# A change to a kernel

A Trainium2 kernel in Tile. Each change is traced through the code before it is run; then its result is given, and at the end why.

## The inputs

The reference program's inputs, by name, type and shape:

~~~text
x: float32 [1, 256, 512]
ctx_1024: float32 [1, 25088, 512]
L0_xattn_Wq: float32 [128, 512]
L0_xattn_bq: float32 [128]
L0_xattn_Wk: float32 [128, 512]
L0_xattn_bk: float32 [128]
L0_xattn_Wv: float32 [512, 512]
L0_xattn_bv: float32 [512]
L0_attn_W_kv_down: float32 [512, 128]
L0_attn_W_k_up: float32 [128, 512]
L0_attn_W_v_up: float32 [128, 512]
L0_attn_W_q: float32 [512, 512]
L0_attn_W_q_rope: float32 [512, 32]
L0_attn_W_k_rope: float32 [128, 32]
L0_attn_W_o: float32 [512, 512]
L0_ffn_gate_w: float32 [8, 512]
L0_ffn_wg: float32 [8, 512, 128]
L0_ffn_wu: float32 [8, 512, 128]
L0_ffn_wd: float32 [8, 128, 512]
~~~

## The kernel

This version passes the check below.

~~~python
import math
from contextlib import ExitStack
import numpy as np
import concourse.bass as bass
import concourse.tile as tile
from concourse import mybir
from concourse.masks import make_identity
from concourse._compat import with_exitstack
F32 = mybir.dt.float32
F32R = mybir.dt.float32r
BF16 = mybir.dt.bfloat16
AF = mybir.ActivationFunctionType
ALU = mybir.AluOpType
AX = mybir.AxisListType
PSUM = bass.MemoryType.PSUM
DRAM = bass.MemoryType.DRAM
P = 128
T = 256
D = 512
KD = D // P
NKEY = 25088
CK = 512
NCH = NKEY // CK
NT = CK // P
E = 8
NH = 16
LAG = 2
MASKED = -3.0e38
def in_order(tc):
    last = {}
    why = mybir.DependencyInfo(mybir.DependencyClass.NoSync, mybir.DependencyReason.DATA)
    for i in list(tc.nc.cur_bb.bb.instructions):
        if i.engine not in (mybir.EngineType.PE, mybir.EngineType.Activation, mybir.EngineType.DVE):
            continue
        if i.engine in last:
            tc.add_manual_dep(i, last[i.engine], why, reason="in_order")
        last[i.engine] = i.name
@with_exitstack
def body(ctx, tc, a, out, nch=NCH):
    nc = tc.nc
    mm = nc.tensor.matmul
    copy, vcopy, tt2 = nc.scalar.copy, nc.vector.tensor_copy, nc.vector.tensor_tensor
    sb = ctx.enter_context(tc.tile_pool(name="sb", bufs=1))
    psum = ctx.enter_context(tc.tile_pool(name="psum", bufs=1, space=PSUM))
    dram = ctx.enter_context(tc.tile_pool(name="dram", bufs=1, space=DRAM))
    def f(t):
        return t.bitcast(F32)
    def split(hi, lo, src):
        copy(hi, src)
        tt2(lo, src, f(hi), ALU.subtract)
    def mm3(ps, ahi, alo, bhi, blo, first, last):
        mm(ps, lhsT=ahi, rhs=bhi, start=first, stop=False)
        mm(ps, lhsT=ahi, rhs=blo, start=False, stop=False)
        mm(ps, lhsT=alo, rhs=bhi, start=False, stop=last)
    def pair(name, shape, tag=None, bufs=1):
        return [sb.tile(shape, F32R, tag=f"{tag or name}{i}", name=f"{name}_{i}", bufs=bufs) for i in range(2)]
    def bank(name):
        return psum.tile([P, D], F32, tag="b", name=name, bufs=6)
    def tmp(name):
        return sb.tile([P, D], F32, tag="tmp", name=name, bufs=2)
    def toks(t):
        return slice(t * P, (t + 1) * P)
    ident = sb.tile([P, P], F32, name="ident")
    make_identity(nc, ident)
    half = sb.tile([P, 1], F32, name="half")
    nc.gpsimd.memset(half, -0.5)
    ones = sb.tile([P, 1], F32, name="ones")
    nc.gpsimd.memset(ones, 1.0)
    x_sb = [sb.tile([P, D], F32, tag=f"x{t}", name=f"x_sb{t}") for t in range(2)]
    bq = sb.tile([P, 1], F32, name="bq")
    bk = sb.tile([P, 1], F32, name="bk")
    bv = sb.tile([P, D], F32, name="bv")
    rows = sb.tile([P, 2], F32, name="rows")
    zacc = sb.tile([P, 2, T], F32, name="zacc")
    nc.vector.memset(zacc, 0.0)
    wv = pair("wv", [P, KD * D], "wvo")
    plain = {"wkvd": D, "wqr": 4 * 64, "wkr": 64, "wku": D, "wvu": D, "wq2": KD * D, "gate": KD * E}
    pw = {n: sb.tile([P, w], F32, name=n) for n, w in plain.items()}
    trig = sb.tile([64, T], F32, name="trig")
    spill = {n: dram.tile([P, 2 * w], F32, name=f"sp_{n}") for n, w in (("wo", KD * D), ("gu", E * 2 * D), ("dn", E * D))}
    todo = [("wv", at, None, at) for at in range(0, KD * D, D)]
    todo += [("gu", at, 2 * D, at // (2 * D) * 4 * D + at % (2 * D)) for at in range(0, E * 2 * D, D)]
    todo += [("dn", at, D, 2 * at) for at in range(0, E * D, D)]
    todo += [("wo", at, KD * D, at) for at in range(0, KD * D, D)]
    mask = sb.tile([P, P], F32, name="mask")
    nc.gpsimd.memset(mask, 0.0)
    nc.gpsimd.affine_select(out=mask, in_=mask, compare_op=ALU.is_ge, fill=MASKED, base=0, pattern=[[-1, P]],
                            channel_multiplier=1)
    identr = sb.tile([P, P], F32R, name="identr")
    vcopy(identr, ident)
    iota8 = sb.tile([P, E], F32, name="iota8")
    nc.gpsimd.iota(iota8, pattern=[[1, E]], base=-E, channel_multiplier=0, allow_small_or_imprecise_dtypes=True)
    def layernorm(xn, x, tag):
        s6 = sb.tile([P, nc.vector.BN_STATS_DIM], F32, tag="s6", name=f"s6{tag}", bufs=2)
        mv = sb.tile([P, 2], F32, tag="mv", name=f"mv{tag}", bufs=2)
        rs = sb.tile([P, 1], F32, tag="rs", name=f"rs{tag}", bufs=2)
        nc.vector.bn_stats(s6, x)
        nc.vector.bn_aggr(mv, s6)
        nc.vector.tensor_scalar(rs, mv[:, 1:2], 1e-5, None, ALU.add)
        nc.gpsimd.tensor_tensor(rs, rs, half, ALU.pow)
        nc.vector.tensor_scalar(xn, x, mv[:, 0:1], rs, ALU.subtract, ALU.mult)
    def transposed(ps, src):
        for j in range(KD):
            nc.tensor.transpose(ps[:, toks(j)], src[:, toks(j)], ident)
        return ps.rearrange("p (j t) -> p j t", j=KD)
    rT, rN, sT, sN, kp, zz = {}, {}, {}, {}, {}, {}
    def load_T(c, cut=1):
        rT[c] = sb.tile([P, KD, CK], F32, tag="rT", name=f"rT{c}", bufs=2)
        for j in range(0, KD, KD // cut):
            s = slice(j, j + KD // cut)
            nc.sync.dma_start(rT[c][:, s, :], a["ctxT"][c, :, s, :])
    def load_N(c):
        rN[c] = sb.tile([P, NT, D], F32, tag="rN", name=f"rN{c}", bufs=2)
        nc.sync.dma_start(rN[c], a["ctxN"][c])
    def split_T(c, cut=1):
        sT[c] = [sb.tile([P, KD, CK], F32R, tag=f"T{i}", name=f"T{i}_{c}", bufs=2 - i) for i in range(2)]
        r = rT.pop(c)
        for j in range(0, KD, KD // cut):
            s = slice(j, j + KD // cut)
            split(sT[c][0][:, s, :], sT[c][1][:, s, :], r[:, s, :])
    def split_N(c):
        sN[c] = pair(f"N{c}", [P, NT, D], "N", 2)
        split(*sN[c], rN.pop(c))
    def kp_mm(c):
        th, tl = sT.pop(c)
        kp[c] = ps = bank(f"kp_ps{c}")
        for j in range(KD):
            mm3(ps, wk[0][:, toks(j)], wk[1][:, toks(j)], th[:, j, :], tl[:, j, :], j == 0, j == KD - 1)
    def kp_out(c):
        ps, kp[c] = kp[c], pair(f"kp{c}", [P, CK], "kp", 2)
        nc.scalar.activation(kp[c][0], ps, AF.Identity, bias=bk)
        nc.vector.scalar_tensor_tensor(kp[c][1], ps, bk, f(kp[c][0]), ALU.add, ALU.subtract)
    def scores(c, p):
        ps = bank(f"sc{c}_{p}").rearrange("p (i t) -> p i t", i=2)
        for i in range(2):
            t = toks(2 * p + i)
            mm3(ps[:, i, :], kp[c][0][:, t], kp[c][1][:, t], qp[0], qp[1], True, True)
        z = sb.tile([P, 2, T], F32, tag="z", name=f"z{c}_{p}", bufs=2)
        nc.scalar.activation(z, ps, AF.Sigmoid, scale=1.0 / math.sqrt(128.0))
        zz[c, p] = pair(f"z{c}_{p}", [P, 2, T], "z", 2 * LAG)
        tt2(zacc, zacc, z, ALU.add)
        split(*zz[c, p], z)
    def av(c, t, q):
        zh, zl = zz[c, t // 2]
        nh, nl = sN[c]
        mm3(acc[q], zh[:, t % 2, toks(q)], zl[:, t % 2, toks(q)], nh[:, t, :], nl[:, t, :],
            c == 0 and t == 0, c == nch - 1 and t == NT - 1)
    def prepare(n):
        for _ in range(min(n, len(todo))):
            name, at, apart, to = todo.pop(0)
            r = sb.tile([P, D], F32, tag="wr", name=f"r_{name}{at}", bufs=2)
            nc.sync.dma_start(r, a[name][:, at:at + D])
            if name == "wv":
                split(wv[0][:, at:at + D], wv[1][:, at:at + D], r)
                continue
            hl = pair(f"w_{name}{at}", [P, D], "w", 2)
            split(*hl, r)
            for i in range(2):
                nc.sync.dma_start(spill[name][:, to + i * apart:to + i * apart + D], f(hl[i]))
    def load_split(n, tag):
        r = sb.tile([P, D], F32, tag="wr", name=f"{n}_r", bufs=2)
        nc.sync.dma_start(r, a[n])
        return r, pair(n, [P, D], tag)
    for t in range(2):
        nc.sync.dma_start(x_sb[t], a["x"][:, t, :])
    wk_r, wk = load_split("wk", "wk")
    load_T(0, 4)
    wq_r, wq = load_split("wq", "at")
    nc.sync.dma_start(bq, a["bq"])
    nc.sync.dma_start(bk, a["bk"])
    load_N(0)
    load_T(1)
    load_N(1)
    nc.sync.dma_start(bv, a["bv"])
    acc = [psum.tile([P, D], F32, tag=f"acc{q}", name=f"acc{q}") for q in range(2)]
    xh, xl = pair("xa", [P, KD, T], "oh")
    xn = [tmp(f"xa{tt}") for tt in range(2)]
    for tt in range(2):
        layernorm(xn[tt], x_sb[tt], f"a{tt}")
    split(*wk, wk_r)
    split_T(0, 4)
    kp_mm(0)
    for tt in range(2):
        split(xh[:, :, toks(tt)], xl[:, :, toks(tt)], transposed(bank(f"xa_ps{tt}"), xn[tt]))
    split(*wq, wq_r)
    qp = pair("qp", [P, T])
    ps = bank("qp_ps")[:, :T]
    for j in range(KD):
        mm3(ps, wq[0][:, toks(j)], wq[1][:, toks(j)], xh[:, j, :], xl[:, j, :], j == 0, j == KD - 1)
    nc.scalar.activation(qp[0], ps, AF.Identity, bias=bq)
    nc.vector.scalar_tensor_tensor(qp[1], ps, bq, f(qp[0]), ALU.add, ALU.subtract)
    kp_out(0)
    split_N(0)
    scores(0, 0)
    scores(0, 1)
    split_T(1)
    per = -(-len(todo) // max(1, nch - 5))
    late = []
    for c in range(nch):
        nx = c + 1 < nch
        now = (0, 1) if c < nch - LAG else (0,)
        if c >= nch - LAG:
            late += [(c, t) for t in range(NT)]
        if c + 2 < nch:
            load_T(c + 2)
            load_N(c + 2)
        if nx:
            kp_mm(c + 1)
            split_N(c + 1)
            kp_out(c + 1)
        if c >= 2:
            prepare(per)
        if c + 2 < nch:
            split_T(c + 2)
        for t in range(NT):
            for q in now:
                av(c, t, q)
            if nx and t in (1, 2):
                scores(c + 1, t - 1)
        if c == 1:
            for n in plain:
                nc.sync.dma_start(pw[n], a[n])
            nc.sync.dma_start(trig, a["trig"])
    prepare(len(todo))
    zs = tmp("zs")[:, :T]
    tt2(zs, zacc[:, 0, :], zacc[:, 1, :], ALU.add)
    ps = bank("rows_ps")
    for tt in range(2):
        mm(ps[:, tt:tt + 1], lhsT=zs[:, toks(tt)], rhs=ones, start=True, stop=True)
    vcopy(rows, ps[:, 0:2])
    for tt in range(2):
        nc.vector.scalar_tensor_tensor(x_sb[tt], bv, rows[:, tt:tt + 1], x_sb[tt], ALU.mult, ALU.add)
    x1 = [sb.tile([P, D], F32, name=f"x1{t}") for t in range(2)]
    x2 = [None, None]
    xT = [sb.tile([P, KD, P], F32, tag=f"xT{t}", name=f"xT{t}") for t in range(2)]
    yT = [None, None]
    oh, ol = pair("o", [P, KD, T], "oh")
    xn = [None, None]
    kbd = [sb.tile([P, 2, 4, T], F32, tag="rT", name=f"kbd{i}", bufs=2) for i in range(2)]
    for i in range(2):
        nc.gpsimd.memset(kbd[i], 0.0)
    kr = sb.tile([32, T], F32, name="kr")
    rm = [pair(f"rm{tt}", [P, P * (tt + 1)]) for tt in range(2)]
    sums = sb.tile([P, 2, NH], F32, name="sums")
    gu, dn = [None] * E, [None] * E
    def load_gu(e, tag, bufs):
        gu[e] = sb.tile([P, 2, 2 * D], F32R, tag=tag, name=f"gu{e}", bufs=bufs)
        nc.sync.dma_start(f(gu[e]), spill["gu"][:, e * 4 * D:(e + 1) * 4 * D].rearrange("p (i w) -> p i w", i=2))
    def load_dn(e, tag, bufs):
        dn[e] = pair(f"dn{e}", [P, D], tag, bufs)
        for i in range(2):
            nc.sync.dma_start(f(dn[e][i]), spill["dn"][:, (2 * e + i) * D:(2 * e + i + 1) * D])
    for e, (tag, bufs) in enumerate((("T0", 2), ("T0", 2), ("T1", 1), ("rN", 2), ("rN", 2))):
        load_gu(e, tag, bufs)
    for e, tag in enumerate(("w", "w", "kp", "kp")):
        load_dn(e, tag, 2)
    def O1(tt):
        o = tmp(f"o{tt}")
        copy(o, acc[tt])
        return o
    def O2(tt, o):
        split(oh[:, :, toks(tt)], ol[:, :, toks(tt)], transposed(bank(f"o_ps{tt}"), o))
    def V(tt):
        ps = bank(f"v_ps{tt}")
        for j in range(KD):
            w = slice(j * D, (j + 1) * D)
            mm3(ps, oh[:, j, toks(tt)], ol[:, j, toks(tt)], wv[0][:, w], wv[1][:, w], j == 0, j == KD - 1)
        tt2(x1[tt], ps, x_sb[tt], ALU.add)
        xn[tt] = tmp(f"xb{tt}")
        layernorm(xn[tt], x1[tt], f"b{tt}")
    def X(tt):
        copy(xT[tt], transposed(bank(f"xb_ps{tt}"), xn[tt]))
    def prod(ps, tt, w):
        for j in range(KD):
            mm(ps, lhsT=w(j), rhs=xT[tt][:, j, :], start=j == 0, stop=j == KD - 1)
    def rotated(n, dst, ps, tt):
        c = sb.tile([32, P], F32, tag="rc", name=f"rc{n}{tt}")
        s = sb.tile([32, P], F32, tag="rsn", name=f"rsn{n}{tt}")
        tt2(c, ps[0:32], trig[0:32, toks(tt)], ALU.mult)
        tt2(s, ps[32:64], trig[32:64, toks(tt)], ALU.mult)
        tt2(dst, c, s, ALU.add)
    ckv, qr = [None] * 2, [None] * 2
    def CKV(tt):
        ps = bank(f"ckv_ps{tt}")[:, 0:P]
        prod(ps, tt, lambda j: pw["wkvd"][:, toks(j)])
        ckv[tt] = sb.tile([P, P], F32, name=f"ckv{tt}")
        copy(ckv[tt], ps)
    def QR(tt):
        ps = bank(f"qr_ps{tt}")[0:64, 0:P]
        prod(ps, tt, lambda j: pw["wqr"][:, 64 * j:64 * (j + 1)])
        qr[tt] = sb.tile([32, P], F32, name=f"qr{tt}")
        rotated("q", qr[tt], ps, tt)
    def KR(tt):
        ps = bank(f"kr_ps{tt}")[0:64, 0:P]
        mm(ps, lhsT=pw["wkr"], rhs=ckv[tt], start=True, stop=True)
        rotated("k", kr[:, toks(tt)], ps, tt)
    def K(tt):
        ps = bank(f"k_ps{tt}").rearrange("p (h g t) -> p h g t", h=2, g=2)
        for g in range(KD):
            mm(ps[:, g // 2, g % 2, :], lhsT=pw["wku"][:, toks(g)], rhs=ckv[tt], start=True, stop=True)
        for h in range(2):
            for j in range(4):
                r = slice(32 * j, 32 * j + 32)
                (copy if j % 2 else vcopy)(kbd[h][r, :, j, toks(tt)], ps[r, h])
    def VS(tt):
        ps = bank(f"vs_ps{tt}")
        mm(ps, lhsT=ckv[tt], rhs=pw["wvu"], start=True, stop=True)
        copy(vs[:, tt, :], ps)
    qps = [None, None]
    def Q(tt, g):
        if g == 0:
            qps[tt] = bank(f"q_ps{tt}").rearrange("p (g t) -> p g t", g=KD)
        prod(qps[tt][:, g, :], tt, lambda j: pw["wq2"][:, j * D + g * P:j * D + (g + 1) * P])
        if g % 2:
            copy(qs[:, tt, g - 1:g + 1, :], qps[tt][:, g - 1:g + 1, :])
    def RM(tt):
        nk = P * (tt + 1)
        ps = bank(f"rm_ps{tt}")[:, :nk]
        mm(ps, lhsT=qr[tt], rhs=kr[:, :nk], start=True, stop=True)
        r = tmp(f"rm{tt}")[:, :nk]
        tt2(r[:, tt * P:], ps[:, tt * P:], mask, ALU.add)
        if tt:
            vcopy(r[:, :P], ps[:, :P])
        split(*rm[tt], r)
    pv = [None, None]
    pr, pt = {}, {}
    def heads(tt, u):
        return (u, 0, 4) if tt == 0 else (u // 2, 2 * (u % 2), 2)
    def S(tt, u):
        g, h0, n = heads(tt, u)
        nk = P * (tt + 1)
        p3 = bank(f"s{tt}_{u}").rearrange("p (h k) -> p h k", h=n)
        mm(p3, lhsT=qs[:, tt, g, :], rhs=kbd[g // 2][:, g % 2, h0:h0 + n, :nk], start=True, stop=False)
        for i in range(2):
            mm(p3, lhsT=identr, rhs=rm[tt][i][:, None, :].broadcast_to([P, n, nk]), start=False, stop=i == 1)
        mx = sb.tile([P, 4], F32, tag="mx", name=f"mx{tt}_{u}", bufs=4)
        nc.vector.tensor_reduce(mx[:, :n], p3, AX.X, ALU.max)
        nc.vector.tensor_scalar(mx[:, :n], mx[:, :n], -0.125, None, ALU.mult)
        pr[tt, u] = sb.tile([P, D], F32, tag="wr", name=f"pr{tt}_{u}", bufs=2).rearrange("p (h k) -> p h k", h=n)
        for i in range(n):
            h = 4 * g + h0 + i
            nc.scalar.activation(pr[tt, u][:, i, :], p3[:, i, :], AF.Exp, bias=mx[:, i:i + 1], scale=0.125,
                                 accum_out=sums[:, tt, h:h + 1])
    def PT(tt, u):
        n = heads(tt, u)[2]
        ps = bank(f"pt{tt}_{u}")
        for i in range(n):
            for kt in range(tt + 1):
                nc.tensor.transpose(ps[:, toks(i * (tt + 1) + kt)], pr[tt, u][:, i, toks(kt)], ident)
        pt[tt, u] = sb.tile([P, D], F32, tag="z", name=f"pt{tt}_{u}", bufs=2)
        vcopy(pt[tt, u], ps)
    def PV(tt, u):
        g, h0, n = heads(tt, u)
        if u == 0:
            pv[tt] = psum.tile([P, KD, P], F32, tag=f"acc{tt}", name=f"pv{tt}")
        for i in range(n):
            r = slice(32 * (h0 + i), 32 * (h0 + i + 1))
            for kt in range(tt + 1):
                mm(pv[tt][r, g, :], lhsT=vs[:, kt, g * P + r.start:g * P + r.stop],
                   rhs=pt[tt, u][:, toks(i * (tt + 1) + kt)], start=kt == 0, stop=kt == tt)
    rT2, att = [None] * 2, [None] * 2
    def R(tt):
        r = sb.tile([P, NH], F32, tag="r", name=f"r{tt}")
        nc.vector.reciprocal(r, sums[:, tt, :])
        rx = tmp(f"rx{tt}")
        vcopy(rx.rearrange("p (h d) -> p h d", h=NH), r[:, :, None].broadcast_to([P, NH, 32]))
        ps = transposed(bank(f"r_ps{tt}"), rx)
        rT2[tt] = tmp(f"rT{tt}").rearrange("p (g t) -> p g t", g=KD)
        copy(rT2[tt], ps)
    def AT(tt):
        at = tmp(f"at{tt}").rearrange("p (g t) -> p g t", g=KD)
        tt2(at, pv[tt], rT2[tt], ALU.mult)
        att[tt] = [t.rearrange("p (g t) -> p g t", g=KD) for t in pair(f"at{tt}", [P, D], "at")]
        split(*att[tt], at)
    def WO(tt):
        ps = bank(f"wo_ps{tt}")
        for g in range(KD):
            w = slice(g * D, (g + 1) * D)
            mm3(ps, att[tt][0][:, g, :], att[tt][1][:, g, :], wo[0][:, w], wo[1][:, w], g == 0, g == KD - 1)
        x2[tt] = sb.tile([P, D], F32, tag=f"x{tt}", name=f"x2{tt}")
        tt2(x2[tt], ps, x1[tt], ALU.add)
        xn[tt] = tmp(f"xc{tt}")
        layernorm(xn[tt], x2[tt], f"c{tt}")
    def Y(tt):
        ps = transposed(bank(f"xc_ps{tt}"), xn[tt])
        split(yhl[0][:, :, toks(tt)], yhl[1][:, :, toks(tt)], ps)
        yT[tt] = sb.tile([P, KD, P], F32, tag=f"xT{tt}", name=f"yT{tt}")
        copy(yT[tt], ps)
    hot = [None, None]
    def LG(tt):
        ps = bank(f"lg_ps{tt}")[:, 0:E]
        for j in range(KD):
            mm(ps, lhsT=yT[tt][:, j, :], rhs=pw["gate"][:, j * E:(j + 1) * E], start=j == 0, stop=j == KD - 1)
        lg = sb.tile([P, E], F32, tag="lg", name=f"lg{tt}")
        m1 = sb.tile([P, 1], F32, tag="m1", name=f"m1{tt}")
        vcopy(lg, ps)
        nc.vector.tensor_reduce(m1, lg, AX.X, ALU.max)
        nc.vector.scalar_tensor_tensor(lg, lg, m1, iota8, ALU.is_ge, ALU.mult)
        nc.vector.tensor_reduce(m1, lg, AX.X, ALU.min)
        hot[tt] = sb.tile([P, E], F32, name=f"hot{tt}")
        nc.vector.tensor_scalar(hot[tt], iota8, m1, None, ALU.is_equal)
    fo = [None, None]
    gps, inter = {}, {}
    def GU(tt, e, i):
        if i == 0:
            gps[tt, e] = bank(f"gu{tt}_{e}").rearrange("p (e w) -> p e w", e=2)
        w = gu[e + i]
        for j in range(KD):
            s = slice(2 * j * P, 2 * (j + 1) * P)
            mm3(gps[tt, e][:, i, :], yhl[0][:, j, toks(tt)], yhl[1][:, j, toks(tt)], w[:, 0, s], w[:, 1, s],
                j == 0, j == KD - 1)
        if i == 0:
            return
        p4 = gps[tt, e].rearrange("p e (i d) -> p e i d", i=2)
        b = e // 2 % 2
        r, q = ft[:, 0, b], ft[:, 1, b]
        nc.scalar.activation(r, p4[:, :, 0, :], AF.Relu)
        nc.vector.scalar_tensor_tensor(q, p4[:, :, 0, :], 0.0, f(r), ALU.max, ALU.mult)
        for k in range(2):
            nc.vector.scalar_tensor_tensor(q[:, k, :], p4[:, k, 1, :], hot[tt][:, e + k:e + k + 1], f(q[:, k, :]),
                                           ALU.mult, ALU.mult)
    def IT(tt, e):
        b = e // 2 % 2
        ps = bank(f"it{tt}_{e}")[:, :2 * P].rearrange("p (e t) -> p e t", e=2)
        for k in range(2):
            nc.tensor.transpose(ps[:, k, :], f(ft[:, 1, b, k, :]), ident)
        split(ft[:, 2, b], ft[:, 3, b], ps)
    def DN(tt, e):
        b = e // 2 % 2
        if e == 0:
            fo[tt] = psum.tile([P, D], F32, tag=f"acc{tt}", name=f"fo{tt}")
        for k in range(2):
            mm3(fo[tt], ft[:, 2, b, k, :], ft[:, 3, b, k, :], dn[e + k][0], dn[e + k][1], e + k == 0, e + k == E - 1)
    def OUT(tt):
        y = tmp(f"y{tt}")
        tt2(y, fo[tt], x2[tt], ALU.add)
        nc.sync.dma_start(out[toks(tt), :], y)
    def AV1(n):
        for _ in range(min(n, len(late))):
            av(*late.pop(0), 1)
    o0 = O1(0)
    AV1(1)
    O2(0, o0)
    AV1(2)
    V(0)
    AV1(5)
    X(0)
    AV1(len(late))
    o1 = O1(1)
    t = sb.tile([P, 4 * D], F32, tag="N0", name="qvs", bufs=2)
    qs = t[:, :2 * D].rearrange("p (i g t) -> p i g t", i=2, g=KD)
    vs = t[:, 2 * D:].rearrange("p (i d) -> p i d", i=2)
    for e, tag in ((5, "N0"), (6, "N1"), (7, "N1")):
        load_gu(e, tag, 2)
    for e in range(4, E):
        load_dn(e, "z", 2 * LAG)
    CKV(0)
    O2(1, o1)
    QR(0)
    KR(0)
    K(0)
    V(1)
    wo = pair("wo", [P, KD * D], "wvo")
    for i in range(2):
        nc.sync.dma_start(f(wo[i]), spill["wo"][:, i * KD * D:(i + 1) * KD * D])
    RM(0)
    VS(0)
    for g in range(KD):
        Q(0, g)
    S(0, 0)
    X(1)
    S(0, 1)
    CKV(1)
    PT(0, 0)
    QR(1)
    S(0, 2)
    PV(0, 0)
    KR(1)
    K(1)
    PT(0, 1)
    VS(1)
    S(0, 3)
    PV(0, 1)
    Q(1, 0)
    PT(0, 2)
    Q(1, 1)
    PV(0, 2)
    RM(1)
    PT(0, 3)
    Q(1, 2)
    PV(0, 3)
    R(0)
    Q(1, 3)
    ft = sb.tile([P, 4 * D], F32R, tag="wq2", name="ft").rearrange("p (n b e d) -> p n b e d", n=4, b=2, e=2)
    yhl = pair("y", [P, KD, T], "oh")
    AT(0)
    fill = {1: lambda: WO(0), 4: lambda: (Y(0), LG(0))}
    S(1, 0)
    for u in range(8):
        if u < 7:
            S(1, u + 1)
        PT(1, u)
        if u in fill:
            fill[u]()
        if u:
            PV(1, u - 1)
    GU(0, 0, 0)
    PV(1, 7)
    R(1)
    GU(0, 0, 1)
    AT(1)
    GU(0, 2, 0)
    IT(0, 0)
    GU(0, 2, 1)
    WO(1)
    DN(0, 0)
    GU(0, 4, 0)
    IT(0, 2)
    GU(0, 4, 1)
    DN(0, 2)
    Y(1)
    GU(0, 6, 0)
    IT(0, 4)
    GU(0, 6, 1)
    LG(1)
    DN(0, 4)
    GU(1, 0, 0)
    IT(0, 6)
    GU(1, 0, 1)
    DN(0, 6)
    OUT(0)
    for e in range(2, E, 2):
        GU(1, e, 0)
        IT(1, e - 2)
        GU(1, e, 1)
        DN(1, e - 2)
    IT(1, E - 2)
    DN(1, E - 2)
    OUT(1)
    in_order(tc)
def _layout(i):
    g = {k: np.asarray(v) for k, v in i.items()}
    def kblk(w):
        k, n = w.shape
        return np.ascontiguousarray(w.reshape(k // P, P, n).transpose(1, 0, 2)).reshape(P, -1)
    ctx = g["ctx_1024"][0]
    r = {}
    r["x"] = g["x"][0].reshape(2, P, D).transpose(1, 0, 2)
    r["ctxN"] = ctx.reshape(NCH, NT, P, D).transpose(0, 2, 1, 3)
    r["ctxT"] = ctx.reshape(NCH, CK, KD, P).transpose(0, 3, 2, 1)
    r["wq"] = kblk(g["L0_xattn_Wq"].T)
    r["wk"] = kblk(g["L0_xattn_Wk"].T)
    r["bq"] = g["L0_xattn_bq"].reshape(P, 1)
    r["bk"] = g["L0_xattn_bk"].reshape(P, 1)
    r["wv"] = kblk(g["L0_xattn_Wv"].T)
    r["bv"] = np.broadcast_to(g["L0_xattn_bv"][None, :], (P, D))
    r["wkvd"] = kblk(g["L0_attn_W_kv_down"])
    r["wku"] = g["L0_attn_W_k_up"]
    r["wvu"] = g["L0_attn_W_v_up"]
    def rope(w):
        sw = np.concatenate([w[:, 16:], w[:, :16]], 1)
        return np.concatenate([w, sw], 1)
    r["wkr"] = kblk(rope(g["L0_attn_W_k_rope"]))
    r["wqr"] = kblk(rope(g["L0_attn_W_q_rope"]))
    r["wq2"] = kblk(g["L0_attn_W_q"])
    r["wo"] = kblk(g["L0_attn_W_o"])
    r["gate"] = kblk(g["L0_ffn_gate_w"].T)
    w = np.stack([g["L0_ffn_wg"], g["L0_ffn_wu"]], 2).reshape(E, KD, P, 2 * P)
    r["gu"] = w.transpose(2, 0, 1, 3).reshape(P, -1)
    r["dn"] = g["L0_ffn_wd"].transpose(1, 0, 2).reshape(P, -1)
    f = np.float32(1.0) / np.float32(10000.0) ** (np.arange(0, 32, 2, dtype=np.float32) / np.float32(32))
    ang = np.outer(np.arange(T, dtype=np.float32), f)
    c, s = np.cos(ang).T, np.sin(ang).T
    r["trig"] = np.concatenate([c, c, -s, s], 0).astype(np.float32)
    return {k: np.ascontiguousarray(v) for k, v in r.items()}
def kernel(**inputs):
    import concourse.bacc as bacc
    from concourse.bass_utils import run_bass_kernel_spmd
    arrays = _layout(inputs)
    nc = bacc.Bacc("TRN2", target_bir_lowering=False, num_devices=1)
    a = {n: nc.dram_tensor(f"in_{n}", v.shape, F32, kind="ExternalInput").ap() for n, v in arrays.items()}
    out = nc.dram_tensor("out_x", (T, D), F32, kind="ExternalOutput").ap()
    with tile.TileContext(nc) as tc:
        body(tc, a, out)
    res = run_bass_kernel_spmd(nc, [{f"in_{n}": v for n, v in arrays.items()}], core_ids=[0])
    return np.asarray(res.results[0]["out_x"]).reshape(1, T, D)
~~~

## The check

Each version is built for the chip and then run in the instruction-level simulator with its race detector on. The run must end, and the outputs must be finite and agree with the reference within bounds. A version can fail by a data race, a semaphore race, a deadlock, NaN or inf, wrong values, a read of memory that it has not written, or a refusal by the build. The simulator fills memory that was never written with NaN and refuses most reads of bytes that still belong to an earlier tile. Tile gives a tile its slot at its first write; tiles of one tag take their slots in the order in which the code first writes them, while other ready work may be reordered; a deadlock over slots is found when the kernel is built.

## Change 1, to the kernel above

~~~diff
--- before.py
+++ after.py
@@ -29,8 +29,9 @@
 def in_order(tc):
     last = {}
     why = mybir.DependencyInfo(mybir.DependencyClass.NoSync, mybir.DependencyReason.DATA)
+    engines = (mybir.EngineType.PE, mybir.EngineType.Activation, mybir.EngineType.DVE, mybir.EngineType.Pool)
     for i in list(tc.nc.cur_bb.bb.instructions):
-        if i.engine not in (mybir.EngineType.PE, mybir.EngineType.Activation, mybir.EngineType.DVE):
+        if i.engine not in engines:
             continue
         if i.engine in last:
             tc.add_manual_dep(i, last[i.engine], why, reason="in_order")
@@ -45,9 +46,9 @@
     dram = ctx.enter_context(tc.tile_pool(name="dram", bufs=1, space=DRAM))
     def f(t):
         return t.bitcast(F32)
-    def split(hi, lo, src):
+    def split(hi, lo, src, eng=nc.vector):
         copy(hi, src)
-        tt2(lo, src, f(hi), ALU.subtract)
+        eng.tensor_tensor(lo, src, f(hi), ALU.subtract)
     def mm3(ps, ahi, alo, bhi, blo, first, last):
         mm(ps, lhsT=ahi, rhs=bhi, start=first, stop=False)
         mm(ps, lhsT=ahi, rhs=blo, start=False, stop=False)
@@ -76,7 +77,8 @@
     wv = pair("wv", [P, KD * D], "wvo")
     plain = {"wkvd": D, "wqr": 4 * 64, "wkr": 64, "wku": D, "wvu": D, "wq2": KD * D, "gate": KD * E}
     pw = {n: sb.tile([P, w], F32, name=n) for n, w in plain.items()}
-    trig = sb.tile([64, T], F32, name="trig")
+    trig = pw["trig"] = sb.tile([64, T], F32, name="trig")
+    plain = list(pw)
     spill = {n: dram.tile([P, 2 * w], F32, name=f"sp_{n}") for n, w in (("wo", KD * D), ("gu", E * 2 * D), ("dn", E * D))}
     todo = [("wv", at, None, at) for at in range(0, KD * D, D)]
     todo += [("gu", at, 2 * D, at // (2 * D) * 4 * D + at % (2 * D)) for at in range(0, E * 2 * D, D)]
@@ -91,14 +93,17 @@
     iota8 = sb.tile([P, E], F32, name="iota8")
     nc.gpsimd.iota(iota8, pattern=[[1, E]], base=-E, channel_multiplier=0, allow_small_or_imprecise_dtypes=True)
     def layernorm(xn, x, tag):
-        s6 = sb.tile([P, nc.vector.BN_STATS_DIM], F32, tag="s6", name=f"s6{tag}", bufs=2)
-        mv = sb.tile([P, 2], F32, tag="mv", name=f"mv{tag}", bufs=2)
-        rs = sb.tile([P, 1], F32, tag="rs", name=f"rs{tag}", bufs=2)
-        nc.vector.bn_stats(s6, x)
-        nc.vector.bn_aggr(mv, s6)
-        nc.vector.tensor_scalar(rs, mv[:, 1:2], 1e-5, None, ALU.add)
-        nc.gpsimd.tensor_tensor(rs, rs, half, ALU.pow)
-        nc.vector.tensor_scalar(xn, x, mv[:, 0:1], rs, ALU.subtract, ALU.mult)
+        n = range(len(x))
+        s6 = [sb.tile([P, nc.vector.BN_STATS_DIM], F32, tag="s6", name=f"s6{tag}{i}", bufs=2) for i in n]
+        mv = [sb.tile([P, 2], F32, tag="mv", name=f"mv{tag}{i}", bufs=2) for i in n]
+        rs = [sb.tile([P, 1], F32, tag="rs", name=f"rs{tag}{i}", bufs=2) for i in n]
+        for i in n:
+            nc.vector.bn_stats(s6[i], x[i])
+            nc.vector.bn_aggr(mv[i], s6[i])
+            nc.vector.tensor_scalar(rs[i], mv[i][:, 1:2], 1e-5, None, ALU.add)
+            nc.gpsimd.tensor_tensor(rs[i], rs[i], half, ALU.pow)
+        for i in n:
+            nc.vector.tensor_scalar(xn[i], x[i], mv[i][:, 0:1], rs[i], ALU.subtract, ALU.mult)
     def transposed(ps, src):
         for j in range(KD):
             nc.tensor.transpose(ps[:, toks(j)], src[:, toks(j)], ident)
@@ -112,19 +117,22 @@
     def load_N(c):
         rN[c] = sb.tile([P, NT, D], F32, tag="rN", name=f"rN{c}", bufs=2)
         nc.sync.dma_start(rN[c], a["ctxN"][c])
-    def split_T(c, cut=1):
-        sT[c] = [sb.tile([P, KD, CK], F32R, tag=f"T{i}", name=f"T{i}_{c}", bufs=2 - i) for i in range(2)]
-        r = rT.pop(c)
-        for j in range(0, KD, KD // cut):
-            s = slice(j, j + KD // cut)
-            split(sT[c][0][:, s, :], sT[c][1][:, s, :], r[:, s, :])
-    def split_N(c):
-        sN[c] = pair(f"N{c}", [P, NT, D], "N", 2)
-        split(*sN[c], rN.pop(c))
-    def kp_mm(c):
-        th, tl = sT.pop(c)
-        kp[c] = ps = bank(f"kp_ps{c}")
-        for j in range(KD):
+    def split_T(c, blocks=(slice(0, KD),), eng=nc.vector):
+        if c not in sT:
+            sT[c] = [sb.tile([P, KD, CK], F32R, tag=f"T{i}", name=f"T{i}_{c}", bufs=2 - i) for i in range(2)]
+        for s in blocks:
+            split(sT[c][0][:, s, :], sT[c][1][:, s, :], rT[c][:, s, :], eng)
+    def split_N(c, blocks=(slice(0, NT),)):
+        if c not in sN:
+            sN[c] = pair(f"N{c}", [P, NT, D], "N", 2)
+        for s in blocks:
+            split(sN[c][0][:, s, :], sN[c][1][:, s, :], rN[c][:, s, :])
+    def kp_mm(c, blocks=range(KD)):
+        th, tl = sT[c]
+        if c not in kp:
+            kp[c] = bank(f"kp_ps{c}")
+        ps = kp[c]
+        for j in blocks:
             mm3(ps, wk[0][:, toks(j)], wk[1][:, toks(j)], th[:, j, :], tl[:, j, :], j == 0, j == KD - 1)
     def kp_out(c):
         ps, kp[c] = kp[c], pair(f"kp{c}", [P, CK], "kp", 2)
@@ -161,39 +169,47 @@
         r = sb.tile([P, D], F32, tag="wr", name=f"{n}_r", bufs=2)
         nc.sync.dma_start(r, a[n])
         return r, pair(n, [P, D], tag)
+    wk_r, wk = load_split("wk", "wk")
     for t in range(2):
         nc.sync.dma_start(x_sb[t], a["x"][:, t, :])
-    wk_r, wk = load_split("wk", "wk")
+    wq_r, wq = load_split("wq", "at")
     load_T(0, 4)
-    wq_r, wq = load_split("wq", "at")
     nc.sync.dma_start(bq, a["bq"])
     nc.sync.dma_start(bk, a["bk"])
+    load_T(1, 2)
     load_N(0)
-    load_T(1)
+    load_T(2)
     load_N(1)
     nc.sync.dma_start(bv, a["bv"])
     acc = [psum.tile([P, D], F32, tag=f"acc{q}", name=f"acc{q}") for q in range(2)]
     xh, xl = pair("xa", [P, KD, T], "oh")
     xn = [tmp(f"xa{tt}") for tt in range(2)]
-    for tt in range(2):
-        layernorm(xn[tt], x_sb[tt], f"a{tt}")
+    warm = sb.tile([P, 1], F32, name="warm")
+    nc.scalar.activation(warm, half, AF.Sigmoid)
     split(*wk, wk_r)
-    split_T(0, 4)
-    kp_mm(0)
-    for tt in range(2):
-        split(xh[:, :, toks(tt)], xl[:, :, toks(tt)], transposed(bank(f"xa_ps{tt}"), xn[tt]))
+    layernorm(xn, x_sb, "a")
     split(*wq, wq_r)
+    xps = [transposed(bank(f"xa_ps{tt}"), xn[tt]) for tt in range(2)]
+    for j in range(2):
+        split_T(0, [j])
+        split(xh[:, :, toks(j)], xl[:, :, toks(j)], xps[j])
+    split_T(0, [2, 3])
+    kp_mm(0, [0, 1])
     qp = pair("qp", [P, T])
     ps = bank("qp_ps")[:, :T]
     for j in range(KD):
         mm3(ps, wq[0][:, toks(j)], wq[1][:, toks(j)], xh[:, j, :], xl[:, j, :], j == 0, j == KD - 1)
+    kp_mm(0, [2, 3])
     nc.scalar.activation(qp[0], ps, AF.Identity, bias=bq)
+    split_T(1, [0, 1])
     nc.vector.scalar_tensor_tensor(qp[1], ps, bq, f(qp[0]), ALU.add, ALU.subtract)
     kp_out(0)
-    split_N(0)
+    split_T(1, [2, 3])
+    kp_mm(1, [0, 1])
     scores(0, 0)
     scores(0, 1)
-    split_T(1)
+    split_N(0, range(NT))
+    kp_mm(1, [2, 3])
     per = -(-len(todo) // max(1, nch - 5))
     late = []
     for c in range(nch):
@@ -201,27 +217,31 @@
         now = (0, 1) if c < nch - LAG else (0,)
         if c >= nch - LAG:
             late += [(c, t) for t in range(NT)]
+        if c + 3 < nch:
+            load_T(c + 3)
         if c + 2 < nch:
-            load_T(c + 2)
             load_N(c + 2)
         if nx:
-            kp_mm(c + 1)
-            split_N(c + 1)
+            if c:
+                kp_mm(c + 1)
+                split_N(c + 1)
             kp_out(c + 1)
         if c >= 2:
             prepare(per)
         if c + 2 < nch:
             split_T(c + 2)
+        if not c:
+            split_N(1)
         for t in range(NT):
             for q in now:
                 av(c, t, q)
             if nx and t in (1, 2):
                 scores(c + 1, t - 1)
-        if c == 1:
-            for n in plain:
-                nc.sync.dma_start(pw[n], a[n])
-            nc.sync.dma_start(trig, a["trig"])
+        if c >= 4 and plain:
+            n = plain.pop()
+            nc.sync.dma_start(pw[n], a[n])
     prepare(len(todo))
+    nc.scalar.activation(warm, half, AF.Exp)
     zs = tmp("zs")[:, :T]
     tt2(zs, zacc[:, 0, :], zacc[:, 1, :], ALU.add)
     ps = bank("rows_ps")
@@ -265,9 +285,11 @@
         for j in range(KD):
             w = slice(j * D, (j + 1) * D)
             mm3(ps, oh[:, j, toks(tt)], ol[:, j, toks(tt)], wv[0][:, w], wv[1][:, w], j == 0, j == KD - 1)
+        return ps
+    def N1(tt, ps):
         tt2(x1[tt], ps, x_sb[tt], ALU.add)
         xn[tt] = tmp(f"xb{tt}")
-        layernorm(xn[tt], x1[tt], f"b{tt}")
+        layernorm([xn[tt]], [x1[tt]], f"b{tt}")
     def X(tt):
         copy(xT[tt], transposed(bank(f"xb_ps{tt}"), xn[tt]))
     def prod(ps, tt, w):
@@ -295,13 +317,13 @@
         mm(ps, lhsT=pw["wkr"], rhs=ckv[tt], start=True, stop=True)
         rotated("k", kr[:, toks(tt)], ps, tt)
     def K(tt):
-        ps = bank(f"k_ps{tt}").rearrange("p (h g t) -> p h g t", h=2, g=2)
-        for g in range(KD):
-            mm(ps[:, g // 2, g % 2, :], lhsT=pw["wku"][:, toks(g)], rhs=ckv[tt], start=True, stop=True)
         for h in range(2):
+            ps = bank(f"k_ps{tt}{h}")[:, :2 * P].rearrange("p (g t) -> p g t", g=2)
+            for g in range(2):
+                mm(ps[:, g, :], lhsT=pw["wku"][:, toks(2 * h + g)], rhs=ckv[tt], start=True, stop=True)
             for j in range(4):
                 r = slice(32 * j, 32 * j + 32)
-                (copy if j % 2 else vcopy)(kbd[h][r, :, j, toks(tt)], ps[r, h])
+                (vcopy if h else copy)(kbd[h][r, :, j, toks(tt)], ps[r])
     def VS(tt):
         ps = bank(f"vs_ps{tt}")
         mm(ps, lhsT=ckv[tt], rhs=pw["wvu"], start=True, stop=True)
@@ -311,8 +333,8 @@
         if g == 0:
             qps[tt] = bank(f"q_ps{tt}").rearrange("p (g t) -> p g t", g=KD)
         prod(qps[tt][:, g, :], tt, lambda j: pw["wq2"][:, j * D + g * P:j * D + (g + 1) * P])
-        if g % 2:
-            copy(qs[:, tt, g - 1:g + 1, :], qps[tt][:, g - 1:g + 1, :])
+        if g == KD - 1:
+            copy(qs[:, tt], qps[tt])
     def RM(tt):
         nk = P * (tt + 1)
         ps = bank(f"rm_ps{tt}")[:, :nk]
@@ -380,7 +402,7 @@
         x2[tt] = sb.tile([P, D], F32, tag=f"x{tt}", name=f"x2{tt}")
         tt2(x2[tt], ps, x1[tt], ALU.add)
         xn[tt] = tmp(f"xc{tt}")
-        layernorm(xn[tt], x2[tt], f"c{tt}")
+        layernorm([xn[tt]], [x2[tt]], f"c{tt}")
     def Y(tt):
         ps = transposed(bank(f"xc_ps{tt}"), xn[tt])
         split(yhl[0][:, :, toks(tt)], yhl[1][:, :, toks(tt)], ps)
@@ -425,11 +447,11 @@
         for k in range(2):
             nc.tensor.transpose(ps[:, k, :], f(ft[:, 1, b, k, :]), ident)
         split(ft[:, 2, b], ft[:, 3, b], ps)
-    def DN(tt, e):
+    def DN(tt, e, k=None):
         b = e // 2 % 2
-        if e == 0:
+        if fo[tt] is None:
             fo[tt] = psum.tile([P, D], F32, tag=f"acc{tt}", name=f"fo{tt}")
-        for k in range(2):
+        for k in (range(2) if k is None else (k,)):
             mm3(fo[tt], ft[:, 2, b, k, :], ft[:, 3, b, k, :], dn[e + k][0], dn[e + k][1], e + k == 0, e + k == E - 1)
     def OUT(tt):
         y = tmp(f"y{tt}")
@@ -442,7 +464,7 @@
     AV1(1)
     O2(0, o0)
     AV1(2)
-    V(0)
+    N1(0, V(0))
     AV1(5)
     X(0)
     AV1(len(late))
@@ -459,55 +481,62 @@
     QR(0)
     KR(0)
     K(0)
-    V(1)
+    VS(0)
+    v1 = V(1)
     wo = pair("wo", [P, KD * D], "wvo")
     for i in range(2):
         nc.sync.dma_start(f(wo[i]), spill["wo"][:, i * KD * D:(i + 1) * KD * D])
     RM(0)
-    VS(0)
+    N1(1, v1)
     for g in range(KD):
         Q(0, g)
+    X(1)
     S(0, 0)
-    X(1)
+    CKV(1)
     S(0, 1)
-    CKV(1)
+    QR(1)
     PT(0, 0)
-    QR(1)
     S(0, 2)
+    KR(1)
     PV(0, 0)
-    KR(1)
     K(1)
     PT(0, 1)
-    VS(1)
     S(0, 3)
     PV(0, 1)
+    VS(1)
+    PT(0, 2)
     Q(1, 0)
-    PT(0, 2)
-    Q(1, 1)
     PV(0, 2)
     RM(1)
+    Q(1, 1)
     PT(0, 3)
     Q(1, 2)
     PV(0, 3)
+    Q(1, 3)
     R(0)
-    Q(1, 3)
     ft = sb.tile([P, 4 * D], F32R, tag="wq2", name="ft").rearrange("p (n b e d) -> p n b e d", n=4, b=2, e=2)
     yhl = pair("y", [P, KD, T], "oh")
     AT(0)
-    fill = {1: lambda: WO(0), 4: lambda: (Y(0), LG(0))}
     S(1, 0)
+    S(1, 1)
     for u in range(8):
-        if u < 7:
-            S(1, u + 1)
+        if u < 6:
+            S(1, u + 2)
         PT(1, u)
-        if u in fill:
-            fill[u]()
+        if u == 1:
+            WO(0)
+        if u == 4:
+            Y(0)
+        if u == 6:
+            LG(0)
+        if u == 6:
+            GU(0, 0, 0)
+        if u == 7:
+            R(1)
         if u:
             PV(1, u - 1)
-    GU(0, 0, 0)
+    GU(0, 0, 1)
     PV(1, 7)
-    R(1)
-    GU(0, 0, 1)
     AT(1)
     GU(0, 2, 0)
     IT(0, 0)
@@ -533,8 +562,11 @@
         GU(1, e, 0)
         IT(1, e - 2)
         GU(1, e, 1)
-        DN(1, e - 2)
+        DN(1, e - 2, 0)
+        if e < E - 2:
+            DN(1, e - 2, 1)
     IT(1, E - 2)
+    DN(1, E - 4, 1)
     DN(1, E - 2)
     OUT(1)
     in_order(tc)
~~~

### Trace

1. The diff, in order.
- `in_order` adds Pool.
- `split` gains `eng`.
- `trig` joins `pw`, and `plain` becomes a list of names.
- `layernorm` takes lists (tags `s6`, `mv`, `rs`).
- `split_T`, `split_N` and `kp_mm` take blocks, and the dicts are no longer popped.
- The prologue is reordered: `load_T(2)` moves up, a `warm` tile is new, `kp_mm(1)` is hoisted.
- The loop prefetches `load_T(c + 3)`, treats c = 0 specially, and loads one `plain` entry per trip from c = 4.
- `V` is divided into `V` and `N1`.
- `K` uses two banks, and `Q` copies once.
- `DN` gains `k`.
- The tail is reordered: `S` runs two ahead, and `R(1)`, `LG(0)` and `GU(0, 0, 0)` move.

2. Pool order. The chain is constants, two `pow`, the `kbd` memsets, then the later `pow`s. Could a `kbd` memset (tag `rT`) block a `pow` it depends on? It waits for `split_T(47)` and `split_T(48)`, which belong to the loop and need no later Pool result. The chain follows the data flow.

3. Names. `list(pw)` has 8 entries, with `trig` last. Pops run at c = 4 to 11 of 49 trips, so the list is empty well before `QR` and `CKV` read. `a["trig"]` has 64 rows, and the tile is [64, T]. Each weight is written before its first read.

4. `layernorm`. With two inputs, two tiles of each tag are live and bufs is 2. Single calls pass one-element lists. `rs[i]` is written by Vector, raised by Pool, and read by Vector on tracked tiles. It closes.

5. Prologue, tag `T1` (one buffer). `split_T(1, [0, 1])` first writes T1_1, which needs every read of T1_0 finished. `kp_mm(0, [2, 3])` stands before it in the code. On PE it follows the qp matmuls, whose inputs are already split. T1_2 at c = 0 needs `kp_mm(1, [2, 3])`, also already written. No cycle.

6. Accumulation. `kp_ps0` stays open while `qp_ps` starts, and `kp_ps1` stays open across `scores(0, ·)`. Could a start clear the open group? The Trainium skill (PSUM) limits the clear to one 2 KiB bank and the quadrants written, and each `bank()` is [P, 512] fp32, a whole bank. Start comes at j = 0 only and stop at j = 3. `kp[c]` is still the bank on the second call, since `kp_out(c)` comes later. First writes are xa0, xa1, kp0, qp, kp1, sc0_0, sc0_1; the seventh reuses xa0, whose reads are done.

7. Tag `rT` (two slots). `load_T(2)` waits for `split_T(0)`. At c = 0 `load_T(3)` waits for `split_T(1)`, already in the code. At c = 20 `load_T(23)` needs `split_T(21)`, issued at c = 19. The last is c = 45, `load_T(48)`, which needs `split_T(46)` from c = 44. Keeping `rT[c]` in the dict does not hold the slot, as release follows accessors.

8. Tags `rN` and `N`. `load_N(2)` at c = 0 needs `split_N(0)`, done in the prologue over blocks 0..3. `split_N(1)` runs at c = 0, before `load_N(3)` at c = 1. `split_N(2)` at c = 1 needs N0 released by the av calls of c = 0, both q. At c = 47 and 48 the late reads leave two chunks live in two slots. `kp` pair 2 needs `scores(0, ·)`, done.

9. Space. Large tiles sum to 8192 (oh), 16384 (wvo), 16384 (rT), 16384 (rN), 24576 (T0, T1), 32768 (N), 8192 (kp), 4096 + 16384 (z), 8192 (w), 4096 each for tmp, wr, wk, at, x, x1, xT, and 15744 + 1024 for `pw`: 196992. Then bv, zacc and qp give 6144; ident, mask and identr 1536; kr 1024; rm 3072; rc and rsn 1024; ckv and qr 2048; sums 128: 211968. Small tiles rounded to 32 bytes: half, ones, bq, bk, rows, iota8 192; s6, mv, rs 192; mx 128; r 64; lg, m1, hot 128: 212672. `warm` makes 212704, against about 212,800 usable. It fits by about 100 bytes.

10. `warm` is written from `half`, which a Pool memset fills, and is only rewritten by the same engine. Nothing reads it.

11. `V`/`N1` and tag `tmp` (two slots). From zs to xc1 the order is zs, o0, xb0, o1, rm0, xb1, rm1, rx0, rT0, at0, xc0, rx1, rT1, at1, xc1. rm0 needs xb0 read by `X(0)`; xb1 needs o1 read by `O2(1)`; rT1 needs xc0 read by `Y(0)` at u = 4, before `R(1)` at u = 7. All closed. `wo` waits for V(1)'s matmuls, already in the code.

12. `K`. For h, g the lhsT is `toks(2 * h + g)`, matching the old g // 2, g % 2 layout. Source `ps[r]` is [32, 2, P], and the destination `kbd[h][r, :, j, toks(tt)]` is [32, 2, P]. The bank has one writer and one reader engine, ordered by the tile. `Q` fills all four g before one copy, ahead of any `S` of that tt.

13. `S` two ahead, with pr in tag `wr`, bufs 2. Does `S(1, 2)` before `PT(1, 0)` deadlock? pr[1,2] is first written by the Exp on ACT, which waits for PE's transposes of pr[1,0]. On PE the matmuls of S(1, 2) come first and do not touch pr; then PT(1, 0) needs only the Exp of S(1, 0), earlier on ACT. The wait crosses engines one way, so there is no loop. DVE runs the max of S(1, 2), then copies pt.

14. Banks in that stretch, six slots. At `PT(1, 5)`, s1_7 is held until that PT finishes. s1_6 frees after PT(1, 4), pt1_4 after its copy, xc_ps0 after ACT passes Exp(1, 6); none needs PT(1, 5). A free bank always arrives. At u = 6 gu0_0 is held, then pt1_7 and r_ps1 are taken: no exhaustion. `pt` (tag `z`, 2) at u needs PV(1, u − 2), issued at u − 1.

15. `R(1)` at u = 7 reads `sums[:, 1, :]`; S(1, 7) was issued at u = 5, so all 16 heads are written. `GU(0, 0, 0)` at u = 6 follows `Y(0)` at u = 4.

16. `DN`. At e = 6: DN(1, 4, 0), IT(1, 6), DN(1, 4, 1), DN(1, 6). IT(1, 6) writes b = 1, and DN(1, 4, 1) reads b = 0. Starts and stops fall on expert 0 and expert 7. `fo` is created once per tt, after `AT(tt)` read `pv`.

17. Weighing. No fault was met. The riskiest new access is the Exp write of pr[1, u + 2] into a two-slot tag; it closes because `PT(1, u)` on PE depends only on earlier Exps. Next is the margin of about 100 bytes. The forecast is a pass.

Verdict before the run: it passes the check (chance of passing: 88 in 100).

### Result

The version passed the check.

## Why change 1 passed

A near version read memory that it had not written, or went out of bounds:

~~~text
RuntimeError: Attempt to read data for psum tensor fo1_5312 (id: 223) accessed memory that's potentially conflicting with
  - fo1_5308 (line 447, id: 222)
~~~

From that version to this one (the hunks that bear on the fault; 8 others are left out):

~~~diff
--- before.py
+++ after.py
@@ -444,5 +450,5 @@
     def DN(tt, e, k=None):
         b = e // 2 % 2
-        if e == 0:
+        if fo[tt] is None:
             fo[tt] = psum.tile([P, D], F32, tag=f"acc{tt}", name=f"fo{tt}")
         for k in (range(2) if k is None else (k,)):
~~~

The place most easily broken is the accumulator of the down projection. `DN` can now be called per expert: at e = 2 the tail issues `DN(1, e - 2, 0)` and then `DN(1, e - 2, 1)`, both with e = 0 inside `DN`. The guard `if fo[tt] is None:` creates `fo1` at the first call only, so `dn[0]` and `dn[1]` add into one tile.

The near version kept `if e == 0:`. Both calls then pass the guard, and the second makes another `fo1` under tag `acc1`, in a pool whose default is `bufs=1`. Its first matmul has `e + k == 0` false, so it accumulates: it must read the bank before anything has been written under the new tile. The message says just that: reading psum tensor `fo1_5312` touched memory conflicting with `fo1_5308`. Only `fo1` is named, and only tt = 1 passes `k`; `DN(0, 0)` still covers both experts in one call.

The deciding rule is the checker's, from the message and the settled check: most reads of bytes that still belong to an earlier tile are refused, and this one was. The code supplies the accumulating first write, and the Trainium skill (PSUM) supplies what a matmul without `first_mm` does. What the near version would give on a chip is not run.

The trace in hindsight. Step 16 decides it: "`fo` is created once per tt". That is true, but it quotes neither `if fo[tt] is None:` nor the two calls with e = 0, and works only the e = 6 trip, so the risk is stated closed rather than shown closed. Step 17 ranks the `pr` slots and the space margin instead. The space sum recounts to 212704 of about 212,800 usable bytes, about 100 spare; the `rT` trips (c = 20, c = 45) and the eight `plain` loads at c = 4 to 11 also hold. The pass settles, for build and simulator, the doubts over the `pr` and bank slots, the hoisted `kp_mm(1)` and the space.

To carry over. When a helper that creates its accumulator tile on a test of one argument is split into several calls, run the first pair of calls by hand: the tile must be created once for the group, no later than the call whose matmul starts it.
